# A change to a kernel

A Trainium2 kernel in raw Bass. Each change is traced through the code before it is run; then its result is given, and at the end why.

## The inputs

From the reference program:

~~~python
kernel_name = 'mk_vit_tower_d1_tok_img4096_r4_6351e1'
~~~

The reference program's inputs, by name, type and shape:

~~~text
x: float32 [32, 128, 64, 2]
L0_tok_log_dt: float32 [128]
L0_tok_B: float32 [128, 64, 2]
L0_tok_inv_A_real: float32 [128, 64]
L0_tok_A_imag: float32 [128, 64]
L0_attn_weight: float32 [1024, 1024]
L0_attn_bias: float32 [1024]
L0_ffn_W: float32 [1024, 1024]
L0_ffn_b: float32 [1024]
L0_ffn_A: float32 [4, 8, 1024]
L0_ffn_Bm: float32 [4, 1024, 8]
L0_ffn_Wr: float32 [4, 1024]
~~~

## The kernel

This version passes the check below. Parts that the changes do not touch are left out, as marked.

~~~python
from contextlib import ExitStack
from math import factorial, log, pi
import concourse.bass as bass
from concourse import mybir
F32 = mybir.dt.float32
F32R = mybir.dt.float32r
F16 = mybir.dt.float16
BF16 = mybir.dt.bfloat16
U32 = mybir.dt.uint32
U16 = mybir.dt.uint16
ALU = mybir.AluOpType
ACT = mybir.ActivationFunctionType
# ... lines 13 to 15 left out
L = 1024
# ... lines 17 to 19 left out
KB = L // P
HT = 8
TT = HT * C
TILES = H // HT
SUB = TT // P
HS = P // C
KL = 3 * ER + 2
HALF = L // 2
# ... lines 28 to 57 left out
FIRST = 2
ACT_FROM = 6
A11, A12, S1, S2, S4, S3, A22 = range(7)
FORMS = 7
EACH = 8
LOWERED = 6
T1, T3, T2, T4 = range(4)
# ... lines 65 to 68 left out
def program(nc, x, log_dt, B, inv_A_real, A_imag, attn_w, attn_b, ffn_w, ffn_b, lora_a, lora_b,
            gate_w, out):
    with ExitStack() as ctx:
# ... lines 72 to 114 left out
        residual = sb("residual", [P, 2, SUB, L])
# ... lines 116 to 119 left out
        forms = sb("forms", [P, FORMS, HALF])
        junk = sb("junk", [P, L], BF16)
        stat_1 = sb("stat_1", [P, 8])
        stat_2 = sb("stat_2", [P, 8])
# ... lines 124 to 140 left out
        m_mean, m_eps, m_bias, m_eps_sum = (m_scale[:, k:k + 1] for k in range(4, 8))
# ... lines 142 to 153 left out
        def by_token(buffer, part):
            return buffer.bitcast(F16).rearrange("p (s l) -> p s l", s=2)[:, part, :]
        def x1_part(part, home):
            return home.bitcast(F16).rearrange("p (s k t) -> p s k t", s=2, k=KB)[:, part, :, :]
        def x1_home(t, i):
            homes = {(0, 1): x2[:, 1, :], (FIRST + 1, 0): residual[:, 1, 0, :]}
            return homes[t, i] if isinstance(t, int) and (t, i) in homes else x1[:, :]
        def x2_part(i, part):
            return x2[:, i, :].bitcast(F16).rearrange("p (s k t) -> p s k t", s=2, k=KB)[:, part, :, :]
        def form_part(f, part):
            return forms[:, f, :].bitcast(F16).rearrange("p (s k t) -> p s k t", s=2, k=KB // 2)[:, part, :, :]
        def form_rows(f):
            return {A11: xn[:, 0:HALF], A12: xn[:, HALF:L], A22: xn_b[:, HALF:L], S1: form_sum[:, :],
                    S2: xn_b[:, 0:HALF], S4: xn[:, HALF:L], S3: form_sum[:, :]}[f]
        def form_slot(f):
            return {A11: 0, A12: 1, A22: 2, S1: 3, S2: 0, S4: 1, S3: 3}[f]
        def again_rows(j):
            return last_again if j == 3 else again
        def again_half(j, a, column):
            if j == 3:
                return last_again[a][:, 2 * column:2 * column + 2, :]
            return again[a][:, column * HALF:(column + 1) * HALF]
        def sum_rows(j, f):
            return {T1: again_half(j, 0, 0), T3: again_half(j, 1, 0), T2: again_half(j, 1, 1), T4: again_half(j, 0, 1)}[f]
# ... lines 178 to 184 stand in the diff
        ps_g1 = ctx.enter_context(nc.psum_tensor("ps_g1", [P, 2, HALF], F32))
        ps_g2 = ctx.enter_context(nc.psum_tensor("ps_g2", [P, 2, HALF], F32))
        ps_a = ctx.enter_context(nc.psum_tensor("ps_a", [P, 2, HALF], F32))
        ps_x = ctx.enter_context(nc.psum_tensor("ps_x", [P, HALF], F32))
        ps_p = ctx.enter_context(nc.psum_tensor("ps_p", [P, HALF], F32))
        def whole(ps):
            return ps[:, :, :].rearrange("p a b -> p (a b)")
        bank_a, bank_b, bank_c = ps_g2[:, 0, :], ps_g2[:, 1, :], ps_x[:, :]
# ... lines 193 to 243 left out
        s_ssq1, s_ssq2 = sem("square_sum1_ready"), sem("square_sum2_ready")
        s_log1, s_log2 = sem("log_var1_ready"), sem("log_var2_ready")
        s_y1, s_y2 = sem("rstd_guess1_ready"), sem("rstd_guess2_ready")
# ... lines 247 to 249 left out
        s_lo1, s_lo2 = sem("x1_lo_ready"), sem("x2_lo_ready")
        s_x1, s_x2 = sem("x1_transposed"), sem("x2_transposed")
        s_g1 = sem("attn_product_done")
        s_h2 = sem("h2_ready")
# ... lines 254 to 260 left out
        s_out = [sem("result_stored_0"), sem("result_stored_1")]
        s_again, s_sum = sem("ffn_weight_rows_loaded_again"), sem("weight_sums_ready")
        s_sum_hi, s_sum_lo, s_sum_t = sem("weight_sums_hi"), sem("weight_sums_lo"), sem("weight_sums_transposed")
# ... lines 264 to 266 left out
        s_form_t = [sem(f"x2_form_{f}_transposed") for f in range(FORMS)]
        s_product, s_taken = sem("ffn_partial_product_done"), sem("ffn_partial_product_taken")
# ... lines 269 to 354 left out
        def _(sp):
# ... lines 356 to 364 left out
            def turn_x(T):
                sp.wait_ge(s_xh, SUB * (T - BY_PE + 1))
                sp.wait_ge(s_xt_sb, T)
                sp.dma_start_transpose(x_halves_t.rearrange("p i q k -> p (i q) k"),
                                       x_halves.rearrange("p i q k -> p (i q k)")).then_inc(s_xht, 16)
# ... lines 370 to 386 left out
            def turn_x1(t, i):
# ... lines 388 to 390 left out
                elif isinstance(t, int) and (t, i) == (FIRST + 1, 0):
                    sp.wait_ge(s_out[0], 64 * FIRST)
# ... lines 393 to 395 left out
                sp.dma_start_transpose(x1_part(0, home), by_token(x1_tok[:, :], 0)).then_inc(s_x1, 16)
                sp.wait_ge(s_lo1, 2 * t + i + 1)
                sp.dma_start_transpose(x1_part(1, home), by_token(x1_tok[:, :], 1)).then_inc(s_x1, 16)
# ... lines 399 to 402 left out
            def turn_lora_b():
                sp.wait_ge(s_lbn, 3)
                sp.dma_start_transpose(lb[:, :, :], lbn_rows.bitcast(F16)).then_inc(s_lbt, 16)
            def turn_x2(t, i):
                if (t, i) == (0, 1):
                    sp.wait_ge(s_g1, 2)
# ... lines 409 to 413 left out
            def store_rows(t, i, p):
                for q in range(HS):
                    sp.dma_start(out_rows[HT * t + HS * i + q, :, :], residual[q * C:(q + 1) * C, p, i, :])\
                        .then_inc(s_out[i], 16)
# ... lines 418 to 420 left out
            def store_pair(t, i, p):
                sp.wait_ge(s_taken, EACH * (t - FIRST) + (5, 8)[i])
                store_rows(t, i, p)
            def load_again(j):
                if j == 3:
                    sp.wait_ge(s_g2, 2 * FIRST)
                else:
# ... lines 428 to 439 stand in the diff
                        sum_tok(j, f)).then_inc(s_sum_t, 16)
            def turn_form(t, f, lowered, used):
# ... lines 442 to 449 stand in the diff
                    forms[:, f, :].bitcast(F16).rearrange("p (a t) -> p a t", t=P),
                    form_tok[:, form_slot(f), :, :].rearrange("p s l -> p (s l)")).then_inc(s_form_t[f], 16)
            def turn_first_forms(t):
                turn_form(t, A11, 1, 1)
                turn_form(t, A12, 1, 2)
            def turn_second_forms(t):
                turn_form(t, S1, 3, 2)
                turn_form(t, A22, 2, 7)
            def turn_third_forms(t):
                turn_form(t, S2, 4, 3)
                turn_form(t, S4, 5, 5)
            def turn_pair_lora(t):
                if isinstance(t, int) and t == FIRST:
                    sp.wait_ge(s_g2, 2 * FIRST)
                else:
                    sp.wait_ge(s_product, EACH * (t - FIRST))
# ... lines 466 to 513 left out
            turn_sums(0)
# ... lines 515 to 517 left out
            turn_lora(1, 0)
            turn_x2(1, 1)
            turn_x(3)
            turn_sums(1)
            load_again(2)
            store(1, 0)
# ... lines 524 to 543 stand in the diff
                turn_first_forms(t)
                if turns:
                    turn_x1(t + 1, 0)
                if loads:
# ... lines 548 to 554 stand in the diff
            step(TILES - 1, 1, loads=False, turns=False)
            turn_third_forms(TILES - 1)
            turn_form(TILES - 1, S3, 6, 6)
            store_pair(TILES - 2, 1, 0)
            turn_pair_lora(TILES - 1)
            store_pair(TILES - 1, 0, 1)
            t, tau = TILES - 1, TILES - 1 - FIRST
            for o in range(2):
                sp.wait_ge(s_taken, EACH * tau + 7 + o)
                for q in range(HS if o == 0 else 2):
                    sp.dma_start(out_rows[HT * t + HS + q, :, o * HALF:(o + 1) * HALF],
                                 residual[q * C:(q + 1) * C, 1, 1, o * HALF:(o + 1) * HALF]).then_inc(s_out[1], 16)
            sp.wait_ge(s_out[0], 64 * TILES)
            sp.wait_ge(s_out[1], 64 * (TILES - 1) + 128)
        @block.tensor
        def _(pe):
            def turn_x(T):
                pe.wait_ge(s_x, 64 * T + 64)
                at_least(pe, s_xt_sb, T)
                for part in range(2):
                    for i in range(SUB):
                        rows = x_raw[:, i, :, :].rearrange("p d (n r) -> p r (d n)", r=2)[:, part, :]
                        mm = pe.transpose(ps_x[:, part * TT + i * P:part * TT + (i + 1) * P], rows,
                                          ident[:, :])
                mm.then_inc(s_xt, 1)
            def s4(T, i):
                whole_words = isinstance(T, int) and 2 * T + i < WHOLE
# ... lines 582 to 597 left out
            def attn_part(t, i, ks, halves=(0, 1), ps=ps_g1):
                for k in ks:
                    for part, ws in ((0, wa_hi), (0, wa_lo), (1, wa_hi)):
                        for o in halves:
                            mm = pe.matmul(ps[:, o, :], x1_part(part, x1_home(t, i))[:, k, :], ws[:, k, o * HALF:(o + 1) * HALF],
                                           start=k == 0 and part == 0 and ws is wa_hi,
                                           stop=k == KB - 1 and part == 1)
                return mm
            def attn(t, i):
                pe.wait_ge(s_x1, 32 * (2 * t + i + 1))
                at_least(pe, s_h2, 2 * t + i)
                attn_part(t, i, range(KB)).then_inc(s_g1, 1)
# ... lines 610 to 698 left out
            pe.wait_ge(s_x1, 32)
# ... lines 700 to 704 left out
            attn_part(0, 0, range(KB), (1,)).then_inc(s_g1, 1)
            turn_x(1)
            turn_lora_a()
            pe.wait_ge(s_x1, 64)
            attn_part(0, 1, range(0, 6), ps=ps_g2)
            attn_part(0, 1, range(6, KB), ps=ps_g2).then_inc(s_g1, 1)
# ... lines 711 to 716 left out
            pe.wait_ge(s_h2, 2)
# ... lines 718 to 725 left out
            def step(t, i, ahead=False):
                b = before(t, i)
                s4(*after(t, i))
                attn(t, i)
                project(*b)
                ffn_part(*b, range(KB))
                if ahead:
                    s4(t + 1, i)
                ffn_end(*b)
            def add_form(bank, f, weights, start):
                for k in range(KB // 2):
                    for part, w in ((0, 0), (0, 1), (1, 0)):
                        mm = pe.matmul(bank, form_part(f, part)[:, k, :], weights(w, k),
                                       start=start and k == 0 and part == 0 and w == 0,
                                       stop=k == KB // 2 - 1 and part == 1, skip_group_check=True)
                return mm
# ... lines 742 to 744 left out
            def plain(row, column):
                def weights(w, k):
                    return (wf_hi, wf_lo)[w][:, KB // 2 * row + k, column * HALF:(column + 1) * HALF]
                return weights
# ... lines 749 to 752 left out
            def project_pair(t):
                tau = t - FIRST
                for f in (A11, A12, S1, A22):
                    pe.wait_ge(s_form_t[f], 16 * tau + 16)
                if isinstance(t, int) and t == FIRST:
                    pe.wait_ge(s_proj_sum, 4 * FIRST)
                    pe.wait_ge(s_wg_gap, 5)
                else:
                    pe.wait_ge(s_pair_sum, 2 * tau)
                for i, first, second in ((0, A11, A12), (1, S1, A22)):
# ... lines 763 to 772 left out
            def product_1(t):
                pe.wait_ge(s_form_t[A11], 16 * (t - FIRST) + 16)
                if isinstance(t, int) and t == FIRST:
                    pe.wait_ge(s_result, 2 * FIRST)
                else:
                    pe.wait_ge(s_taken, EACH * (t - FIRST))
                add_form(bank_a, A11, plain(0, 0), True).then_inc(s_product, 1)
            def product_2(t):
                pe.wait_ge(s_form_t[A12], 16 * (t - FIRST) + 16)
                if not isinstance(t, int) or t > FIRST:
                    pe.wait_ge(s_taken, EACH * (t - FIRST) - 1)
                add_form(bank_b, A12, plain(1, 0), True)
# ... lines 785 to 809 stand in the diff
                pe.wait_ge(s_taken, EACH * (t - FIRST) + 6)
                add_lora(bank_a, 1, 1).then_inc(s_product, 1)
            def pair_step(t):
                s4(t, 1)
                last_lora(t - 2)
                attn(t, 0)
# ... lines 816 to 820 left out
                if not isinstance(t, int) or t < TILES - 1:
                    s4(t + 1, 0)
                attn(t, 1)
                second_products(t - 1)
            step(1, 0)
            step(1, 1)
            step(2, 0, ahead=True)
            attn(2, 1)
            attn(3, 0)
            s4(3, 1)
            product_1(2)
            project_pair(2)
# ... lines 833 to 841 stand in the diff
            pair_step(t)
            last_lora(t - 1)
            product_2(t)
            product_1(t)
            project_pair(t)
            product_5(t)
            product_6(t)
            second_products(t)
            last_lora(t)
        @block.scalar
        def _(act):
# ... lines 853 to 857 left out
            def split_x(T):
                act.wait_ge(s_x, 32 * T + 32 * (BY_PE + 1))
                if not isinstance(T, int):
                    act.wait_ge(s_xht, 16 * (T - BY_PE))
                for i in range(SUB):
                    words = x_raw[:, i, 0, :].bitcast(U16).rearrange("p (n q) -> p q n", q=4)
                    act.activation(x_halves[:, i, :, :].rearrange("p q (d n) -> p q d n", d=2),
                                   words.unsqueeze(2).broadcast_to((P, 4, 2, N)), ACT.Copy).then_inc(s_xh, 1)
            def join_x(T):
                act.wait_ge(s_xht, 16 * (T - BY_PE + 1))
                act.wait_ge(s_terms, 4 * T)
                words = x_t[:, :, :].bitcast(U16).rearrange("p r (i k s) -> p i r s k", i=SUB, s=2)
                for i in range(SUB):
                    a = act.activation(words[:, i, :, :, :],
                                       x_halves_t[:, i, :, :].rearrange("p (r s) k -> p r s k", s=2), ACT.Copy)
                a.then_inc(s_xt_sb, 1)
            def phases(T, i):
                at_least(act, s_frac, 2 * T + i)
                for k in range(HS):
                    a = act.activation(phase[:, k, :], steps_b[:, :], ACT.Identity,
                                       scale=z_turn[:, bass.ds(T * HT + HS * i + k, 1)], bias=quarter[:, :])
                a.then_inc(s_quarter, 1)
            def decays(T, i):
                at_least(act, s_u, 2 * T + i)
                for k in range(HS):
                    a = act.activation(decay[:, k, :], steps_b[:, :], ACT.Exp,
                                       scale=z_re[:, bass.ds(T * HT + HS * i + k, 1)])
                a.then_inc(s_decay, 1)
            def sines(T, i):
                act.wait_ge(s_frac, 2 * T + i + 1)
                act.activation(turn[:, :, :], turn[:, :, :], ACT.Sin, scale=-BELOW_TWO_PI).then_inc(s_sin, 1)
                act.preload_act_table_set("natural_log_exp_and_others")
            def high_u(T, i):
                act.wait_ge(s_u, 2 * T + i + 1)
                act.wait_ge(s_s4, 2 * T + i - 1)
                act.activation(u_split[:, i, 0, :, :], turn[:, :, :], ACT.Copy).then_inc(s_u_hi, 1)
            def high_m(T, i):
                act.wait_ge(s_m, 2 * T + i + 1)
                act.wait_ge(s_s4, 2 * T + i - 1)
                act.activation(m_split[:, i, 0, :, :], m[:, :, :], ACT.Copy).then_inc(s_m_hi, 1)
            def square_1(T, i):
                act.wait_ge(s_nm1, 2 * T + i + 1)
                act.activation(junk[:, :], whole(ps_a), ACT.Square, bias=stat_1[:, 1:2],
                               accum_out=stat_1[:, 2:3]).then_inc(s_ssq1, 1)
            def square_2(t, i, p):
                act.wait_ge(s_nm2, 2 * t + i + 1)
                act.activation(junk[:, :], residual[:, p, i, :], ACT.Square, bias=stat_2[:, 1:2],
                               accum_out=stat_2[:, 2:3]).then_inc(s_ssq2, 1)
            def rstd_guess(T, i, stat, ready, log, done, added=eps[:, :]):
                act.wait_ge(ready, 2 * T + i + 1)
                act.activation(stat[:, 3:4], stat[:, 2:3], ACT.Ln, bias=added, scale=1 / L).then_inc(log, 1)
                act.wait_ge(log, 2 * T + i + 1)
                act.activation(stat[:, 4:5], stat[:, 3:4], ACT.Exp, scale=-0.5).then_inc(done, 1)
            def high_1(T, i):
                J = 2 * T + i
                if by_act(T, i):
                    act.wait_ge(s_shift, J + 1 - ACT_FROM)
                    act.wait_ge(s_lo1, J)
                    act.activation(y[:, :], whole(ps_a), ACT.Identity, scale=stat_1[:, 7:8], bias=stat_1[:, 0:1])\
                        .then_inc(s_xn1, 1)
                act.wait_ge(s_xn1, J + 1)
                at_least(act, s_x1, 32 * (2 * T + i))
                act.activation(by_token(x1_tok[:, :], 0), y[:, :], ACT.Copy).then_inc(s_hi1, 1)
# ... lines 921 to 1007 left out
            decays(1, 0)
            ffn_hi(11, 12, 13)
            phases(1, 0)
            copy_x(1)
            ffn_hi(14)
            square_2(0, 0, 0)
            rstd_guess(0, 0, stat_2, s_ssq2, s_log2, s_y2)
# ... lines 1015 to 1019 left out
            sines(1, 0)
            phases(1, 1)
            square_2(0, 1, 0)
            rstd_guess(0, 1, stat_2, s_ssq2, s_log2, s_y2)
            gate_exp(0, 0)
            square_1(1, 0)
            rstd_guess(1, 0, stat_1, s_ssq1, s_log1, s_y1, m_eps)
            high_2(0, 1)
            decays(1, 1)
            high_1(1, 0)
            sines(1, 1)
            copy_x(2)
            decays(2, 0)
            phases(2, 0)
            def pair_exp(t):
                act.wait_ge(s_pair_soft, 7 * (t - FIRST) + 2)
# ... lines 1036 to 1047 stand in the diff
                act.wait_ge(s_xn2, 2 * t + 1)
                if isinstance(t, int) and t == FIRST:
                    act.wait_ge(s_x2, 64 * FIRST)
                else:
                    act.wait_ge(s_form_t[S2], 16 * (t - FIRST))
                    act.wait_ge(s_form_t[S4], 16 * (t - FIRST))
                act.activation(form_tok[:, 0:2, 0, :], xn[:, :].rearrange("p (a l) -> p a l", a=2), ACT.Copy)\
                    .then_inc(s_form_hi, 1)
            def high_form(t, f, ready):
                tau = t - FIRST
                if f == A22:
                    act.wait_ge(s_xn2, 2 * t + 2)
                    if isinstance(t, int) and t == FIRST:
                        act.wait_ge(s_sum_lo, 12)
                    else:
                        act.wait_ge(s_form_t[A22], 16 * tau)
                else:
                    act.wait_ge(s_form, 4 * tau + ready)
                    if f == S1:
                        at_least(act, s_form_t[S3], 16 * tau)
                    else:
                        act.wait_ge(s_form_t[{S2: A11, S4: A12, S3: S1}[f]], 16 * tau + 16)
                act.activation(form_tok[:, form_slot(f), 0, :], form_rows(f), ACT.Copy).then_inc(s_form_hi, 1)
            def step(t, i, waves):
                n = after(t, i)
                square_1(*n)
                rstd_guess(*n, stat_1, s_ssq1, s_log1, s_y1, m_eps)
                if waves:
# ... lines 1076 to 1079 left out
                square_2(t, i, t % 2)
                rstd_guess(t, i, stat_2, s_ssq2, s_log2, s_y2)
                gate_exp(*before(t, i))
                if waves:
                    high_u(t + 1, i)
                high_2(t, i)
            def waves_ahead(T, i):
                phases(T, i)
                decays(T, i)
            def first_half(t, p, waves=True, paired=True, sums=False):
                square_1(t, 1)
                rstd_guess(t, 1, stat_1, s_ssq1, s_log1, s_y1, m_eps)
                if paired:
                    high_form(t - 1, S2, 2)
                    high_form(t - 1, S4, 3)
                if waves:
                    high_m(t + 1, 0)
                high_1(t, 1)
                if waves:
                    sines(t + 1, 0)
                    phases(t + 1, 1)
                square_2(t, 0, p)
                rstd_guess(t, 0, stat_2, s_ssq2, s_log2, s_y2)
                if paired:
                    pair_exp(t - 1)
                else:
                    gate_exp(t - 1, 1)
                if waves:
# ... lines 1108 to 1117 stand in the diff
                    high_m(t + 1, 1)
                    high_1(t + 1, 0)
                    sines(t + 1, 1)
                    if x:
                        split_x(t + 2)
                square_2(t, 1, p)
                rstd_guess(t, 1, stat_2, s_ssq2, s_log2, s_y2)
                if waves:
# ... lines 1126 to 1136 stand in the diff
            step(1, 1, True)
            split_x(3)
            high_sums(1)
            waves_ahead(3, 0)
# ... lines 1141 to 1152 stand in the diff
            t = TILES - 2
            first_half(t, 0)
            decays(t + 1, 1)
            second_half(t, 0, x=False)
            t = TILES - 1
            first_half(t, 1, waves=False)
            second_half(t, 1, waves=False)
            high_form(t, S2, 2)
            high_form(t, S4, 3)
            high_form(t, S3, 4)
            pair_exp(t)
            act.wait_ge(s_taken, EACH * (t - FIRST) + 8)
            for q in range(2, HS):
                act.dma_start(out_rows[HT * t + HS + q, :, HALF:L], residual[q * C:(q + 1) * C, 1, 1, HALF:L])\
                    .then_inc(s_out[1], 16)
        @block.gpsimd
        def _(pool):
# ... lines 1170 to 1205 left out
            pool.partition_all_reduce(m_top[:, 2:4], m_top[:, 0:2], P, bass.bass_isa.ReduceOp.max)\
                .then_inc(s_m_top, 1)
            top_over_partitions(0)
            top_over_partitions(1)
            pool.iota(standard[:, :], pattern=[[1, 1]], base=0, channel_multiplier=0,
                      allow_small_or_imprecise_dtypes=True)
# ... lines 1212 to 1218 stand in the diff
                                          (T4, low_2, low_2, high_2)):
                    at_least(pool, s_sum, 4 * j + f)
                    pool.tensor_tensor(out_, less, of, ALU.subtract).then_inc(s_sum, 1)
            def add_first_form(t):
                tau = t - FIRST
                pool.wait_ge(s_xn2, 2 * t + 2)
                if not isinstance(t, int) or t > FIRST:
                    pool.wait_ge(s_form_lo, LOWERED * tau)
# ... lines 1227 to 1233 stand in the diff
                pool.wait_ge(s_form_lo, LOWERED * tau + 1)
                pool.wait_ge(s_form, 4 * tau + 2)
                pool.tensor_tensor(xn[:, HALF:L], xn[:, HALF:L], xn_b[:, 0:HALF], ALU.subtract).then_inc(s_form, 1)
                if beside:
                    pool.wait_ge(s_g1, 2 * t + 3)
                pool.wait_ge(s_form_lo, LOWERED * tau + 3)
                pool.tensor_tensor(form_sum[:, :], xn_b[:, HALF:L], xn_b[:, 0:HALF], ALU.subtract).then_inc(s_form, 1)
# ... lines 1241 to 1248 left out
            add_other_forms(TILES - 1, beside=False)
        @block.vector
        def _(dve):
# ... lines 1252 to 1258 left out
            def round_turns(T, i):
                J = 2 * T + i
                dve.wait_ge(s_quarter, J + 1)
                if isinstance(T, int):
                    at_least(dve, s_s4, min(J, WHOLE))
                dve.tensor_scalar(turn[:, :, :], phase[:, :, :], MAGIC, MAGIC, ALU.add, ALU.subtract)\
                    .then_inc(s_round, 1)
                dve.wait_ge(s_round, J + 1)
                dve.tensor_tensor(turn[:, :, :], turn[:, :, :], phase[:, :, :], ALU.subtract).then_inc(s_frac, 1)
            def make_u(T, i):
                dve.wait_ge(s_sin, 2 * T + i + 1)
                dve.wait_ge(s_decay, 2 * T + i + 1)
                dve.scalar_tensor_tensor(out=turn[:, :, :], in0=decay[:, :, :], scalar=USCALE, in1=turn[:, :, :],
                                         op0=ALU.mult, op1=ALU.mult).then_inc(s_u, 1)
            def low_u(T, i):
                dve.wait_ge(s_u_hi, 2 * T + i + 1 - WHOLE)
                dve.tensor_tensor(u_split[:, i, 1, :, :], turn[:, :, :], u_split[:, i, 0, :, :], ALU.subtract)\
                    .then_inc(s_u_lo, 1)
# ... lines 1277 to 1302 left out
            def make_m(T, i):
# ... lines 1304 to 1319 left out
            def low_m(T, i):
                dve.wait_ge(s_m_hi, 2 * T + i + 1 - WHOLE)
                dve.tensor_tensor(m_split[:, i, 1, :, :], m[:, :, :], m_split[:, i, 0, :, :], ALU.subtract)\
                    .then_inc(s_m_lo, 1)
            def keep_h(T, i):
                J = 2 * T + i
                dve.wait_ge(s_s4, J + 1)
                dve.scalar_tensor_tensor(out=h_tok[:, i, :], in0=whole(ps_a), scalar=m_unscale, in1=bias_bc[:, :],
                                         op0=ALU.mult, op1=ALU.add, accum_out=stat_1[:, 0:1]).then_inc(s_htok, 1)
                dve.wait_ge(s_htok, J + 1)
                dve.tensor_scalar(stat_1[:, 1:2], stat_1[:, 0:1], m_mean, m_bias, ALU.mult, ALU.add)\
                    .then_inc(s_nm1, 1)
# ... lines 1332 to 1342 left out
            def normalise_1(T, i):
                J = 2 * T + i
                newton(J, stat_1, s_y1, s_nw1, m_eps_sum)
                if by_act(T, i):
                    dve.tensor_scalar(stat_1[:, 0:1], stat_1[:, 1:2], stat_1[:, 7:8], None, ALU.mult)\
                        .then_inc(s_shift, 1)
                    return
                at_least(dve, s_lo1, J)
                dve.tensor_scalar(y[:, :], whole(ps_a), stat_1[:, 1:2], stat_1[:, 7:8],
                                  ALU.add, ALU.mult).then_inc(s_xn1, 1)
            def low_1(T, i):
                dve.wait_ge(s_hi1, 2 * T + i + 1)
                at_least(dve, s_x1, 32 * (2 * T + i))
                dve.tensor_tensor(by_token(x1_tok[:, :], 1), y[:, :], by_token(x1_tok[:, :], 0), ALU.subtract)\
                    .then_inc(s_lo1, 1)
# ... lines 1358 to 1363 stand in the diff
                                         in1=h_tok[:, i, :], op0=ALU.mult, op1=ALU.add,
                                         accum_out=stat_2[:, 0:1]).then_inc(s_h2, 1)
                dve.wait_ge(s_h2, j + 1)
                dve.tensor_scalar(stat_2[:, 1:2], stat_2[:, 0:1], -1 / L, None, ALU.mult).then_inc(s_nm2, 1)
            def normalise_2(t, i, p=0):
                j = 2 * t + i
                newton(j, stat_2, s_y2, s_nw2)
                if isinstance(t, int) and t <= FIRST:
# ... lines 1372 to 1374 left out
                if isinstance(t, int) and t == FIRST and i:
                    dve.wait_ge(s_sum_lo, 12)
                normal = xn_b if i and not (isinstance(t, int) and t < FIRST) else xn
                dve.tensor_scalar(normal[:, :], residual[:, p, i, :], stat_2[:, 1:2], stat_2[:, 7:8], ALU.add, ALU.mult)\
# ... lines 1379 to 1413 left out
            def finish(t, i):
                dve.wait_ge(s_g2, 2 * t + i + 1)
                dve.scalar_tensor_tensor(out=residual[:, t % 2, i, :], in0=whole(ps_g2), scalar=unscale[:, 1:2],
                                         in1=residual[:, t % 2, i, :], op0=ALU.mult, op1=ALU.add).then_inc(s_result, 1)
# ... lines 1418 to 1591 left out
            dve.wait_ge(s_lo1, 1)
# ... lines 1593 to 1602 left out
            normalise_1(0, 1)
            lora_scales()
            low_1(0, 1)
# ... lines 1606 to 1608 left out
            keep_h2(0, 0)
            round_turns(1, 0)
            normalise_2(0, 0)
# ... lines 1612 to 1618 left out
            make_m(1, 0)
            make_u(1, 0)
            dve.wait_ge(s_wf_0, 32)
            keep_h2(0, 1, ps=ps_g2)
            gate_begin(0, 0)
            keep_h(1, 0)
            gate_end(0, 0)
            normalise_2(0, 1)
            normalise_1(1, 0)
            round_turns(1, 1)
            low_1(1, 0)
# ... lines 1630 to 1637 stand in the diff
                        .then_inc(s_sum_lo, 1)
            def difference_of_lora_a():
                low, high = wg[:, 0:KB // 2, :, :], wg[:, KB // 2:KB, :, :]
                dve.wait_ge(s_lbt, 16)
                dve.wait_ge(s_wg_lo, 1)
                dve.tensor_tensor(wg_gap, high[:, :, 0, :], low[:, :, 0, :], ALU.subtract).then_inc(s_wg_gap, 1)
# ... lines 1644 to 1652 left out
            def low_first(t):
                dve.wait_ge(s_form_hi, LOWERED * (t - FIRST) + 1)
                dve.tensor_tensor(form_tok[:, 0:2, 1, :], xn[:, :].rearrange("p (a l) -> p a l", a=2),
                                  form_tok[:, 0:2, 0, :], ALU.subtract).then_inc(s_form_lo, 1)
            def low_form(t, f, ready):
                dve.wait_ge(s_form_hi, LOWERED * (t - FIRST) + ready)
                dve.tensor_tensor(form_tok[:, form_slot(f), 1, :], form_rows(f), form_tok[:, form_slot(f), 0, :],
                                  ALU.subtract).then_inc(s_form_lo, 1)
            def take(t, bank, place, made, order):
                dve.wait_ge(s_product, EACH * (t - FIRST) + made)
                at_least(dve, s_taken, EACH * (t - FIRST) + order)
                dve.scalar_tensor_tensor(out=place, in0=bank, scalar=unscale[:, 1:2], in1=place, op0=ALU.mult,
                                         op1=ALU.add).then_inc(s_taken, 1)
            def take_p1(t, p):
                take(t, bank_a, quadrant(p, 0, 0), 1, 0)
            def take_p5(t, p):
                take(t, bank_c, quadrant(p, 1, 1), 2, 1)
            def take_p6(t, p):
                take(t, bank_a, quadrant(p, 0, 1), 3, 2)
            def end_11(t, p):
                take(t, bank_b, quadrant(p, 0, 0), 4, 3)
            def end_12(t, p):
                take(t, bank_c, quadrant(p, 0, 1), 5, 4)
            def take_p7(t, p):
                take(t, bank_a, quadrant(p, 1, 0), 6, 5)
            def end_21(t, p):
                take(t, bank_b, quadrant(p, 1, 0), 7, 6)
            def end_22(t, p):
                take(t, bank_a, quadrant(p, 1, 1), 8, 7)
            def pair_gate_begin(t):
                tau = t - FIRST
                both = ps_p[:, 0:4 * G].rearrange("p (i a g) -> p i a g", i=SUB, a=2)
                dve.wait_ge(s_pair, tau + 1)
                dve.tensor_scalar(proj_pair[:, :, :], both[:, :, 0, :], lora_down, None, ALU.mult).then_inc(s_pair_sum, 1)
                dve.wait_ge(s_pair_sum, 2 * tau + 1)
                dve.scalar_tensor_tensor(out=proj_pair[:, :, :], in0=both[:, :, 1, :], scalar=lora_down,
                                         in1=proj_pair[:, :, :], op0=ALU.mult, op1=ALU.add).then_inc(s_pair_sum, 1)
                dve.wait_ge(s_pair_sum, 2 * tau + 2)
                dve.tensor_reduce(stat_p[:, 0, :], proj_pair[:, :, ER:G], AX.X, ALU.max).then_inc(s_pair_soft, 1)
                dve.wait_ge(s_pair_soft, 7 * tau + 1)
                dve.tensor_scalar(stat_p[:, 1, :], stat_p[:, 0, :], gate_unscale, -1.0, ALU.mult, ALU.mult)\
                    .then_inc(s_pair_soft, 1)
            def pair_gate_end(t):
                tau = t - FIRST
                dve.wait_ge(s_pair_exp, 2 * tau + 2)
                dve.reciprocal(stat_p[:, 3, :], stat_p[:, 2, :]).then_inc(s_pair_soft, 1)
                dve.wait_ge(s_pair_soft, 7 * tau + 3)
# ... lines 1700 to 1705 left out
                dve.wait_ge(s_pair_soft, 7 * tau + 5)
                if isinstance(t, int) and t == FIRST:
                    dve.wait_ge(s_lora_t, 32 * FIRST)
                else:
                    dve.wait_ge(s_pair_t, 16 * tau)
                dve.tensor_copy(lora_split_pair[:, :, 0:2 * ER].rearrange("p i (a b) -> p i a b", a=2),
                                lora_pair[:, :, :].unsqueeze(2).broadcast_to((P, SUB, 2, ER))).then_inc(s_pair_soft, 1)
                dve.wait_ge(s_pair_soft, 7 * tau + 6)
                dve.tensor_tensor(lora_split_pair[:, :, 2 * ER:3 * ER], lora_pair[:, :, :],
                                  lora_split_pair[:, :, 0:ER], ALU.subtract).then_inc(s_pair_soft, 1)
            def step(t, i):
# ... lines 1717 to 1731 left out
            def next_h(T, i, t, k, following):
# ... lines 1733 to 1741 left out
            def pair_step(t, p, ended=True, following=True):
# ... lines 1743 to 1765 left out
                take_p5(t - 1, 1 - p)
                low_first(t)
                take_p6(t - 1, 1 - p)
                if following:
                    next_h(t + 1, 0, t, 1, True)
                keep_h2(t, 1, p)
                if following:
                    make_u(t + 1, 1)
                end_11(t - 1, 1 - p)
                normalise_2(t, 1, p)
                end_12(t - 1, 1 - p)
                take_p7(t - 1, 1 - p)
                if following:
                    low_u(t + 1, 1)
                low_form(t, A22, 2)
                low_form(t, S1, 3)
                end_21(t - 1, 1 - p)
            step(1, 0)
            low_sums(0)
            difference_of_lora_a()
            step(1, 1)
            low_sums(1)
            finish(1, 0)
            next_h(2, 1, 2, 0, True)
            keep_h2(2, 0, 0)
            make_u(3, 0)
            gate_begin(1, 1)
# ... lines 1793 to 1815 stand in the diff
            pair_step(TILES - 2, 0)
            t = TILES - 1
            pair_step(t, 1, following=False)
            end_22(t - 1, 0)
            low_form(t, S2, 4)
            low_form(t, S4, 5)
            low_form(t, S3, 6)
            take_p1(t, 1)
            pair_gate_begin(t)
            pair_gate_end(t)
            take_p5(t, 1)
            take_p6(t, 1)
            end_11(t, 1)
            end_12(t, 1)
            take_p7(t, 1)
            end_21(t, 1)
# ... lines 1832 to 1848 left out
~~~

## The check

Each version is built for the chip and then run in the instruction-level simulator with its race detector on. The run must end, and the outputs must be finite and agree with the reference within bounds. A version can fail by a data race, a semaphore race, a deadlock, NaN or inf, wrong values, a read of memory that it has not written, or a refusal by the build. The simulator fills memory that was never written with NaN and refuses most reads of bytes that still belong to an earlier tile.

## Change 1, to the kernel above

~~~diff
--- before.py
+++ after.py
@@ -178,7 +178,7 @@
         def sum_tok(j, f):
             if f == T1:
                 return params[:, HALF:L].bitcast(F16)
-            return forms[:, S2 if f == T4 and j == 3 else 3 + f, :].bitcast(F16)
+            return (residual[:, 1, 1, 0:HALF] if f == T4 and j == 3 else forms[:, 3 + f, :]).bitcast(F16)
         def sum_part(j, f, part):
             flat = sum_tok(j, f)[:, part * HALF:(part + 1) * HALF]
             return flat.rearrange("p (a b) -> p a b", b=HALF // 2) if j == 3 else flat
@@ -428,12 +428,12 @@
                     at_least(sp, s_sum_lo, 4 * j)
                 for half in range(2):
                     sp.dma_start(again_rows(j)[half], ffn_rows[j + KB // 2 * half]).then_inc(s_again, 16)
-            def turn_sums(j):
+            def turn_sums(j, chosen=(T1, T3, T2, T4)):
                 if j == 0:
                     sp.wait_ge(s_wf_0, 32)
                     sp.wait_ge(s_wf[0], 96)
                     sp.wait_ge(s_wf[1], 128)
-                for f in (T1, T3, T2, T4):
+                for f in chosen:
                     sp.wait_ge(s_sum_lo, 4 * j + f + 1)
                     sp.dma_start_transpose(
                         combined[:, f, :, :, j * P:(j + 1) * P].rearrange("p s k o -> p (s k) o"),
@@ -442,8 +442,8 @@
                 sp.wait_ge(s_form_lo, LOWERED * (t - FIRST) + lowered)
                 if isinstance(t, int) and t == FIRST:
                     sp.wait_ge(s_g2, 2 * FIRST - 1 if f <= A12 else 2 * FIRST)
-                    if f >= S2:
-                        sp.wait_ge(s_sum_t, 192 if f == A22 else 256)
+                    if f > S2:
+                        sp.wait_ge(s_sum_t, 192 if f == A22 else 240)
                 else:
                     sp.wait_ge(s_product, EACH * (t - FIRST - 1) + used)
                 sp.dma_start_transpose(
@@ -524,20 +524,23 @@
             load_x(4)
             turn_x1(2, 1)
             turn_lora(1, 1)
-            turn_sums(2)
+            turn_first_forms(2)
             load_again(3)
             turn_x1(3, 0)
-            turn_first_forms(2)
+            turn_x(4)
+            turn_sums(2)
             store(1, 1)
-            turn_x(4)
+            turn_sums(3, (T1, T3, T2))
             turn_second_forms(2)
-            turn_sums(3)
-            def step(t, p, stored=True, loads=True, turns=True):
+            turn_third_forms(2)
+            turn_sums(3, (T4,))
+            def step(t, p, stored=True, loads=True, turns=True, third=True):
                 if stored:
                     store_pair(t - 2, 1, p)
                 if loads:
                     load_x(t + 2)
-                turn_third_forms(t - 1)
+                if third:
+                    turn_third_forms(t - 1)
                 turn_x1(t, 1)
                 turn_pair_lora(t - 1)
                 turn_form(t - 1, S3, 6, 6)
@@ -548,7 +551,7 @@
                     turn_x(t + 2)
                 store_pair(t - 1, 0, 1 - p)
                 turn_second_forms(t)
-            step(3, 1, stored=False)
+            step(3, 1, stored=False, third=False)
             for t in range(4, TILES - 2):
                 step(t, t % 2)
             step(TILES - 2, 0, loads=False)
@@ -785,25 +788,32 @@
             def product_5(t):
                 pe.wait_ge(s_form_t[S1], 16 * (t - FIRST) + 16)
                 if isinstance(t, int) and t == FIRST:
-                    pe.wait_ge(s_sum_t, 256)
+                    pe.wait_ge(s_sum_t, 240)
                 add_form(bank_c, S1, added(T1), True).then_inc(s_product, 1)
             def product_6(t):
                 pe.wait_ge(s_form_t[S2], 16 * (t - FIRST) + 16)
                 pe.wait_ge(s_taken, EACH * (t - FIRST) + 1)
+                if isinstance(t, int) and t == FIRST:
+                    pe.wait_ge(s_sum_t, 240)
                 add_form(bank_a, S2, added(T2), False).then_inc(s_product, 1)
-            def second_products(t):
+            def product_3(t):
+                pe.wait_ge(s_form_t[S4], 16 * (t - FIRST) + 16)
+                pe.wait_ge(s_taken, EACH * (t - FIRST) + 2)
+                add_form(bank_c, S4, plain(1, 1), False)
+            def second_products(t, third=True):
                 tau = t - FIRST
                 pe.wait_ge(s_pair_t, 16 * tau + 16)
                 add_lora(bank_b, 0, 0).then_inc(s_product, 1)
-                pe.wait_ge(s_form_t[S4], 16 * tau + 16)
-                pe.wait_ge(s_taken, EACH * tau + 2)
-                add_form(bank_c, S4, plain(1, 1), False)
+                if third:
+                    product_3(t)
                 add_lora(bank_c, 0, 1).then_inc(s_product, 1)
                 pe.wait_ge(s_form_t[S3], 16 * tau + 16)
                 pe.wait_ge(s_taken, EACH * tau + 3)
                 add_form(bank_a, S3, added(T3), False).then_inc(s_product, 1)
                 pe.wait_ge(s_form_t[A22], 16 * tau + 16)
                 pe.wait_ge(s_taken, EACH * tau + 4)
+                if isinstance(t, int) and t == FIRST:
+                    pe.wait_ge(s_sum_t, 256)
                 add_form(bank_b, A22, added(T4), True)
                 add_lora(bank_b, 1, 0).then_inc(s_product, 1)
             def last_lora(t):
@@ -833,9 +843,13 @@
             product_2(2)
             product_5(2)
             product_6(2)
+            product_3(2)
+            pe.wait_ge(s_x1, 32 * (2 * 3 + 1 + 1))
+            pe.wait_ge(s_h2, 2 * 3 + 1)
+            attn_part(3, 1, range(0, KB // 2))
             s4(4, 0)
-            attn(3, 1)
-            second_products(2)
+            attn_part(3, 1, range(KB // 2, KB)).then_inc(s_g1, 1)
+            second_products(2, third=False)
             with pe.Fori(4, TILES - 1) as t:
                 pair_step(t)
             t = TILES - 1
@@ -1036,12 +1050,14 @@
                 for i in range(SUB):
                     act.activation(gates_pair[:, i, :], proj_pair[:, i, ER:G], ACT.Exp, scale=gate_unscale,
                                    bias=stat_p[:, 1, i:i + 1], accum_out=stat_p[:, 2, i:i + 1]).then_inc(s_pair_exp, 1)
-            def high_sums(j):
+            def high_sums(j, chosen=(T1, T3, T2, T4)):
                 if j == 0:
                     act.wait_ge(s_lbt, 16)
-                for f in (T1, T3, T2, T4):
+                for f in chosen:
                     act.wait_ge(s_sum, 4 * j + f + 1)
                     at_least(act, s_sum_t, 64 * j)
+                    if j == 3 and f == T4:
+                        act.wait_ge(s_out[1], 64 * FIRST)
                     act.activation(sum_part(j, f, 0), sum_rows(j, f), ACT.Copy, scale=scale[:, 1:2])\
                         .then_inc(s_sum_hi, 1)
             def high_first(t):
@@ -1108,10 +1124,10 @@
                     high_u(t + 1, 0)
                 if paired:
                     high_form(t - 1, S3, 4)
+                high_first(t)
                 if sums:
                     high_sums(2)
-                high_first(t)
-            def second_half(t, p, waves=True, sums=False, x=True):
+            def second_half(t, p, waves=True, x=True):
                 if waves:
                     square_1(t + 1, 0)
                     rstd_guess(t + 1, 0, stat_1, s_ssq1, s_log1, s_y1, m_eps)
@@ -1126,11 +1142,42 @@
                     high_u(t + 1, 1)
                 high_form(t, A22, 0)
                 high_form(t, S1, 1)
-                if sums:
-                    high_sums(3)
                 if waves and x:
                     join_x(t + 2)
                     waves_ahead(t + 2, 0)
+            def first_pair():
+                square_1(3, 0)
+                rstd_guess(3, 0, stat_1, s_ssq1, s_log1, s_y1, m_eps)
+                high_1(3, 0)
+                high_m(3, 1)
+                split_x(4)
+                sines(3, 1)
+                square_2(2, 1, 0)
+                rstd_guess(2, 1, stat_2, s_ssq2, s_log2, s_y2)
+                high_sums(3, (T1, T3, T2))
+                high_u(3, 1)
+                high_form(2, A22, 0)
+                high_form(2, S1, 1)
+                high_form(2, S2, 2)
+                high_form(2, S4, 3)
+                join_x(4)
+                phases(4, 0)
+                high_sums(3, (T4,))
+                square_1(3, 1)
+                rstd_guess(3, 1, stat_1, s_ssq1, s_log1, s_y1, m_eps)
+                decays(4, 0)
+                high_m(4, 0)
+                high_1(3, 1)
+                sines(4, 0)
+                phases(4, 1)
+                square_2(3, 0, 1)
+                rstd_guess(3, 0, stat_2, s_ssq2, s_log2, s_y2)
+                pair_exp(2)
+                high_u(4, 0)
+                high_form(2, S3, 4)
+                high_first(3)
+                decays(4, 1)
+                second_half(3, 1)
             step(1, 0, True)
             high_sums(0)
             waves_ahead(2, 1)
@@ -1141,12 +1188,11 @@
             join_x(3)
             first_half(2, 0, paired=False, sums=True)
             decays(3, 1)
-            second_half(2, 0, sums=True)
+            first_pair()
             def pair_step(t, p):
                 first_half(t, p)
                 decays(t + 1, 1)
                 second_half(t, p)
-            pair_step(3, 1)
             with act.Fori(2, TILES // 2 - 1) as two:
                 pair_step(2 * two, 0)
                 pair_step(2 * two + 1, 1)
@@ -1212,7 +1258,7 @@
             def sum_weights(j):
                 pool.wait_ge(s_again, 32 * j + 32)
                 if j == 3:
-                    pool.wait_ge(s_g1, 2 * FIRST + 2)
+                    pool.wait_ge(s_lo1, 2 * FIRST + 3)
                 low, high = again_half(j, 0, 0), again_half(j, 1, 0)
                 low_2, high_2 = again_half(j, 0, 1), again_half(j, 1, 1)
                 for f, out_, less, of in ((T1, low, high, low), (T3, high, high_2, high), (T2, high_2, high_2, low),
@@ -1227,7 +1273,7 @@
                 pool.tensor_tensor(form_sum[:, :], xn_b[:, 0:HALF], xn_b[:, HALF:L], ALU.add).then_inc(s_form, 1)
             def add_other_forms(t, beside=True):
                 tau = t - FIRST
-                if beside:
+                if beside and not (isinstance(t, int) and t == FIRST):
                     pool.wait_ge(s_s4, 2 * t + 4)
                 pool.wait_ge(s_form, 4 * tau + 1)
                 pool.tensor_tensor(xn_b[:, 0:HALF], form_sum[:, :], xn[:, 0:HALF], ALU.subtract).then_inc(s_form, 1)
@@ -1358,6 +1404,8 @@
             def keep_h2(t, i, p=0, ps=ps_g1):
                 j = 2 * t + i
                 dve.wait_ge(s_g1, j + 1)
+                if isinstance(t, int) and (t, i) == (FIRST + 1, 1):
+                    dve.wait_ge(s_sum_t, 256)
                 if not isinstance(t, int) or t >= 2:
                     dve.wait_ge(s_out[i], 64 * (t - 1))
                 dve.scalar_tensor_tensor(out=residual[:, p, i, :], in0=whole(ps), scalar=unscale[:, 0:1],
@@ -1630,8 +1678,8 @@
             make_m(1, 1)
             make_u(1, 1)
             low_2(0, 1)
-            def low_sums(j):
-                for f in (T1, T3, T2, T4):
+            def low_sums(j, chosen=(T1, T3, T2, T4)):
+                for f in chosen:
                     dve.wait_ge(s_sum_hi, 4 * j + f + 1)
                     dve.scalar_tensor_tensor(out=sum_part(j, f, 1), in0=sum_rows(j, f), scalar=scale[:, 1:2],
                                              in1=sum_part(j, f, 0), op0=ALU.mult, op1=ALU.subtract)\
@@ -1793,23 +1841,53 @@
             normalise_2(2, 0, 0)
             gate_end(1, 1)
             low_u(3, 0)
-            low_sums(2)
+            low_first(2)
             keep_h(3, 0)
             finish(1, 1)
+            normalise_1(3, 0)
             make_m(3, 1)
-            normalise_1(3, 0)
+            low_1(3, 0)
             round_turns(3, 1)
-            low_1(3, 0)
             low_m(3, 1)
-            low_first(2)
+            low_sums(2)
             keep_h2(2, 1, 0)
             make_u(3, 1)
             normalise_2(2, 1, 0)
+            low_sums(3, (T1, T3, T2))
             low_u(3, 1)
             low_form(2, A22, 2)
             low_form(2, S1, 3)
-            low_sums(3)
-            pair_step(3, 1, ended=False)
+            low_form(2, S2, 4)
+            low_form(2, S4, 5)
+            low_sums(3, (T4,))
+            keep_h(3, 1)
+            make_m(4, 0)
+            normalise_1(3, 1)
+            take_p1(2, 0)
+            round_turns(4, 0)
+            low_1(3, 1)
+            low_m(4, 0)
+            take_p5(2, 0)
+            keep_h2(3, 0, 1)
+            make_u(4, 0)
+            pair_gate_begin(2)
+            normalise_2(3, 0, 1)
+            pair_gate_end(2)
+            low_u(4, 0)
+            take_p6(2, 0)
+            low_form(2, S3, 6)
+            low_first(3)
+            next_h(4, 0, 3, 1, True)
+            keep_h2(3, 1, 1)
+            make_u(4, 1)
+            end_11(2, 0)
+            normalise_2(3, 1, 1)
+            end_12(2, 0)
+            take_p7(2, 0)
+            low_u(4, 1)
+            low_form(3, A22, 2)
+            low_form(3, S1, 3)
+            end_21(2, 0)
             with dve.Fori(2, TILES // 2 - 1) as two:
                 pair_step(2 * two, 0)
                 pair_step(2 * two + 1, 1)
~~~

### Trace

**Step 1. Inventory, in diff order.**
- `sum_tok`: the T4, j=3 token buffer moves from `forms[:, S2]` to `residual[:, 1, 1, 0:HALF]`.
- SP `turn_sums` gains `chosen`; `turn_form` drops the `s_sum_t` wait for S2 and lowers S4/S3 from 256 to 240.
- SP schedule: first forms, `load_again(3)`, `turn_x1(3,0)`, `turn_x(4)`, sums 2, store, sums 3 (three), second forms, third forms, T4. `step(3)` skips third forms.
- PE: `product_5` and `product_6` wait 240, the A22 product waits 256; `product_3` is split out; `attn(3,1)` is cut around `s4(4,0)`.
- ACT: `high_sums` gains `chosen` and a wait on `s_out[1]`; `high_first` precedes `high_sums(2)`; `first_pair` replaces two pair halves.
- Pool: `sum_weights(3)` waits `s_lo1` 7; `add_other_forms(2)` loses its `s_s4` wait.
- DVE: `keep_h2(3,1)` waits `s_sum_t` 256; the order for tiles 2 and 3 is written out.

**Step 2. Is the residual slice free when T4 is written?** `residual[:,1,1]` held tile 1, half 1. `finish(1,1)` fills it and `store(1,1)` sends it. ACT waits `s_out[1], 64 * FIRST` = 128, which is eight DMAs of 16: tiles 0 and 1. The next store on `s_out[1]` is `store_pair(2,1,..)`, far later, so only those eight can meet the count. The DVE low half waits `s_sum_hi` 16, so it follows ACT. The x1 home for (3,0) is `residual[:,1,0,:]`, other bytes. The slice is 512 fp32, 1024 fp16, the same size as a `forms` row, and already SBUF.

**Step 3. Is it kept until it has been transposed?** The next writer is `keep_h2(3,1,1)`, and it now waits `s_sum_t` 256, all sixteen transposes at 16 each. That closes it. SP issues T4 before `step(3)`, and nothing before T4 needs `keep_h2(3,1)`.

**Step 4. Can 192 or 240 be met by the wrong transposes?** DMAs complete out of order, as the Trainium skill's DMA page says, so a shared count is suspect. SP now issues T1, T3, T2 of j=3 before A22 waits 192. But each needs `s_sum_lo` of at least 13, hence `s_sum_hi` 13, and ACT's `high_sums(3)` first passes `at_least(act, s_sum_t, 192)` with only twelve issued. So 192 was full before the thirteenth started. For 240: T4 is issued after SP passes `turn_form(S4)`, which waits 240 itself. No T4 increment exists before fifteen are complete. PE's 240 therefore means T1, T3 and T2 have landed.

**Step 5. Form destinations.** Rows: S2=3, S4=4, S3=5, A22=6. Sums use 4 (T3), 5 (T2), 6 (T4, j<3). A22 needs T4 of j=2: 192. S4 and S3 need T3 and T2 of j=3: 240. Row 3 no longer holds sum tokens, so S2 needs no such wait; its `s_g2` wait stays. A11 and A12 go to rows 0 and 1, untouched by sums, so moving them ahead of sums 2 is harmless.

**Step 6. `form_tok` counts.** ACT order: first (1), A22 (2), S1 (3), S2 (4), S4 (5), S3 (6), first of tile 3 (7). DVE: `low_first(2)` 1, A22 2, S1 3, S2 4, S4 5, S3 6, `low_first(3)` LOWERED+1 = 7. SP waits 1, 1, 3, 2, 4, 5, 6. They agree. S2 and S4 overwrite slots 0 and 1 only after `s_form_t[A11]` and `[A12]` reach 16; `high_first(3)` waits for S2 and S4.

**Step 7. Pool's dropped wait.** Without `s_s4` 8, `xn_b[:,0:HALF]` is rewritten after `s_form` 1, when Pool's own S1 addition has completed. The other reader of xn_b's low half is that addition; A22 reads the high half. `xn[:,HALF:L]` waits `s_form_lo` 1, `form_sum` waits `s_form_lo` 3. Those data waits remain. For `sum_weights(3)`, the rows' arrival is guarded by `s_again` 128. The lines placing `last_again` are left out; no printed line makes `s_g1` 6 guard its bytes, since `load_again(3)` wrote them under `s_g2` 4 alone.

**Step 8. Is there a cycle before tile 3?** `low_first(2)` needs `high_first(2)`, now ahead of `high_sums(2)`. `keep_h(3,0)` needs the `s4(3,0)` PE issued ahead. ACT `square_1(3,0)` then runs, `normalise_1(3,0)`, `high_1(3,0)`, `low_1(3,0)` give `s_lo1` 7. Pool can then make sums 3. `make_m(3,1)` precedes DVE's wait in `low_1`, while ACT does `high_1` before `high_m(3,1)`: consistent. `low_m(3,1)`, `low_sums(2)`, SP's `turn_x(4)` (after `split_x(4)`) and sums 2 follow. `normalise_2(2,1)` comes before `low_sums(3)`, and ACT has `square_2(2,1)` before `high_sums(3)`. `high_u(3,1)` and `low_u(3,1)` both follow the three sums. No cycle.

**Step 9. Tile 3.** PE runs attn(3,0), s4(3,1), product_1, project_pair, product_2, 5, 6, 3. `take_p1` gives taken 1, which product_6 needs; `take_p5` gives 2, which product_3 needs; DVE runs both before `keep_h2(3,0)`. PE then waits `s_x1` 256 and `s_h2` 7. SP reaches `turn_x1(3,1)` after T4, and T4 low precedes `keep_h(3,1)` on DVE; `low_1(3,1)` precedes `take_p5`. `s4(4,0)` needs u of (4,0): ACT `high_u(4,0)` after `pair_exp(2)`, DVE `low_u(4,0)` after `pair_gate_end(2)`; project_pair is already issued. `end_11` wants product 4, after `attn_part(3,1)`; `next_h(4,0,..)` wants `s4(4,0)`. `keep_h2(3,1)` gets `s_g1` 8 before it. Bodies of `next_h` and `load_x` are left out, but are called in the old order.

**Step 10. PSUM.** The split attention sets `start` only at k=0 in `ps_g1`; `s4(4,0)` sits between, in `ps_a` by what `keep_h` reads. Clearing is per bank, so the partial sums survive. product_3 accumulates into bank_c after `take_p5` read it; the next reader is `end_12`, gated by product 5. In between only `add_lora(bank_b)` and other tensors are written. product_6 likewise follows `take_p1`. The A22 product starts bank_b after taken 4 (`end_11`) and `s_sum_t` 256. DVE's eight takes keep orders 0 to 6 here, with `end_22` left to the loop's first trip as the tail of tile 3's old step did.

**Step 11. Overwrites by tile 3.** `normalise_2(3,0)` writes xn after `low_form(2,S4)` on DVE; `normalise_2(3,1)` writes xn_b after `low_form(2,S3)`. Pool and ACT reads of those halves are implied by `s_form` and `s_form_hi`.

**Step 12. Forecast.** No fault was found in the printed lines. The riskiest new access is T4's tokens in `residual[:,1,1]`, closed by ACT's `s_out[1]` wait and `dve.wait_ge(s_sum_t, 256)`; the remaining risk lies in left-out lines. A pass is expected.

Verdict before the run: it passes the check (chance of passing: 82 in 100).

### Result

The version passed the check.

## Why change 1 passed

A near version failed with a semaphore race:

~~~text
SemaphoreRace: SP (I-307) waits for semaphore $204 weight_sums_transposed >= 224, which can be met by SP (I-289) (incremented it to 208), SP (I-291) (incremented it to 224) and also by SP (I-291) (incremented it to 224), SP (I-293) (incremented it to 240): on hardware the wait may pass after either.
~~~

From that version to this one:

~~~diff
--- before.py
+++ after.py
@@ -444,5 +444,5 @@
                     sp.wait_ge(s_g2, 2 * FIRST - 1 if f <= A12 else 2 * FIRST)
                     if f > S2:
-                        sp.wait_ge(s_sum_t, {A22: 192, S4: 224, S3: 240}[f])
+                        sp.wait_ge(s_sum_t, 192 if f == A22 else 240)
                 else:
                     sp.wait_ge(s_product, EACH * (t - FIRST - 1) + used)
@@ -789,5 +789,5 @@
                 pe.wait_ge(s_form_t[S1], 16 * (t - FIRST) + 16)
                 if isinstance(t, int) and t == FIRST:
-                    pe.wait_ge(s_sum_t, 208)
+                    pe.wait_ge(s_sum_t, 240)
                 add_form(bank_c, S1, added(T1), True).then_inc(s_product, 1)
             def product_6(t):
~~~

Most fragile are the counts on `s_sum_t`, which all weight-sum transposes share. The SP queue now issues T1, T3 and T2 of j=3 together, so the counts 208 and 224 belong to no particular transpose; only 240, the total, stands for all three. Issue order does not fix completion order, as the Trainium skill's DMA page says of DMAs sharing one semaphore.

In the near version S4 waited for 224. The message says this can be met by I-289 and I-291, or by I-291 and I-293. With {T1, T3} done T3's buffer is free; with {T3, T2} it is too, but by count {T1, T2} makes 224 as well, and then it is not. The rule, from the message, is that a wait different increments can meet is refused. The message prints only instruction numbers, but 224 is S4's entry in the near version's `turn_form`, and 208, 224 and 240 are the totals after T1, T3 and T2 of j=3 in issue order. The message does not name `product_5`'s wait for 208, and it was not run separately.

Here both wait for 240, the sum of everything in flight. T4 cannot stand in: `turn_sums(3, (T4,))` follows `turn_third_forms(2)`, whose S4 wait already needed 240. The 192 for A22 is safe because `at_least(act, s_sum_t, 64 * j)` holds the j=3 sums back until all twelve earlier transposes are complete. T4's new tokens in `residual[:, 1, 1, 0:HALF]` are guarded by `s_out[1]` at 128 before and `dve.wait_ge(s_sum_t, 256)` after.

The trace in hindsight. The forecast was right. Step 4 decided it: it asked whether 192 or 240 could be met by the wrong transposes and closed both, by the gate at 192 in `high_sums(3)` and by SP's own 240 wait before T4. That is the point on which the near version failed. Step 7 left the bytes of `last_again` open and step 9 rested on left-out bodies of `next_h` and `load_x`; the pass shows the checker found no fault there in this run, and says nothing about the chip.

To carry over. When a change puts several DMAs that share one semaphore in flight together, check for each wait that no DMA on that semaphore which it does not count can start before the total it asks for is reached.
